# A change to a kernel

A Trainium2 kernel in Tile for eight cores. Each change is traced through the code before it is run; then its result is given, and at the end why.

## The inputs

From the reference program:

~~~python
kernel_name = 'mk_xattn_ffn_d2_seqx_r8_82fae3'
~~~

The reference program's inputs, by name, type and shape, before any split over the cores:

~~~text
x: bfloat16 [64, 128, 128]
ctx_1024: bfloat16 [64, 120, 128]
L0_xattn_W: bfloat16 [128, 128]
L0_xattn_b: bfloat16 [128]
L0_ffn_gate_w: bfloat16 [128, 8]
L0_ffn_sh_gate: bfloat16 [128, 256]
L0_ffn_sh_up: bfloat16 [128, 256]
L0_ffn_sh_down: bfloat16 [256, 128]
L0_ffn_rt_gate: bfloat16 [8, 128, 256]
L0_ffn_rt_up: bfloat16 [8, 128, 256]
L0_ffn_rt_down: bfloat16 [8, 256, 128]
L1_xattn_Wq: bfloat16 [128, 128]
L1_xattn_bq: bfloat16 [128]
L1_xattn_Wk: bfloat16 [128, 128]
L1_xattn_bk: bfloat16 [128]
L1_xattn_Wv: bfloat16 [128, 128]
L1_xattn_bv: bfloat16 [128]
L1_ffn_W_in: bfloat16 [2040, 128]
L1_ffn_b_in: bfloat16 [2040]
L1_ffn_W_out: bfloat16 [128, 2040]
~~~

## The kernel

This version passes the check below.

~~~python
import numpy as np
from concourse import mybir
from concourse.libnrt import PhysicalAddress, get_dma_mask_from_physical, logical_to_physical_core_id
N_GROUPS = 2
GT = 4
M = 120
BIG = 2.0**30
def input_shard_spec():
    s = (("core_a", "core_b", "hbm"), None, None)
    return {"x": s, "ctx_1024": s}
def _tree_tables():
    inner = np.zeros((128, 128), np.float32)
    leaf = np.zeros((128, 128), np.float32)
    for n in range(255):
        col = inner[:, n] if n < 127 else leaf[:, n - 127]
        k, rights = n, 0
        while k:
            up, right = (k - 1) // 2, (k - 1) % 2
            col[up] = BIG if right else -BIG
            rights += right
            k = up
        col[127] = -BIG * rights
    return inner, leaf
def kernel(tc, ins, outs):
    nc = tc.nc
    f32, bf16, fp16 = mybir.dt.float32, mybir.dt.bfloat16, mybir.dt.float16
    Act, Alu, AX = mybir.ActivationFunctionType, mybir.AluOpType, mybir.AxisListType
    out = outs[0]
    V, S, T, G = nc.vector, nc.scalar, nc.tensor, nc.gpsimd
    tree_i, tree_l = _tree_tables()
    sel = np.zeros((128, 8, 128), np.float32)
    for e in range(8):
        sel[e, e, :] = 1.0
    np_bf, np_h = mybir.dt.np(bf16), mybir.dt.np(fp16)
    eye = np.eye(128, dtype=np.float32)
    ident_dram = nc.inline_tensor(eye.astype(np_bf), name="ident")
    identh_dram = nc.inline_tensor(eye.astype(np_h), name="identh")
    tri_dram = nc.inline_tensor(np.concatenate([tree_i, tree_l], axis=1).astype(np_bf), name="tri")
    sel_dram = nc.inline_tensor(sel.reshape(128, 1024).astype(np_bf), name="sel")
    rank8 = np.tile(8.0 - np.arange(8, dtype=np.float32), (128, 4, 1))
    rank_dram = nc.inline_tensor(rank8.reshape(128, 32), name="rank8")
    import contextlib
    with contextlib.ExitStack() as stack:
        wp = stack.enter_context(tc.sbuf_pool(name="weights", bufs=1))
        sp = stack.enter_context(tc.sbuf_pool(name="work", bufs=2))
        pp = stack.enter_context(tc.psum_pool(name="psum", bufs=4))
        ps = stack.enter_context(tc.psum_pool(name="psum_small", bufs=2))
        pa = stack.enter_context(tc.psum_pool(name="psum_acc", bufs=2))
        xin = [wp.tile([128, GT, 128], bf16, name=f"xin{g}") for g in range(2)]
        ctx = [wp.tile([M, GT, 132], bf16, name=f"ctx{g}") for g in range(2)]
        ident = wp.tile([128, 128], bf16, name="ident")
        idh = wp.tile([128, 128], fp16, name="idh")
        w0 = wp.tile([128, 128], bf16, name="w0")
        vecs = wp.tile([128, 3], bf16, name="vecs")
        wqkv = wp.tile([128, 3, 128], bf16, name="wqkv")
        bv4 = wp.tile([1, 512], bf16, name="bv4")
        gw = wp.tile([128, 8], bf16, name="gw")
        sel_t = wp.tile([128, 1024], bf16, name="sel_t")
        tri = wp.tile([128, 256], bf16, name="tri")
        rank = wp.tile([128, 4, 8], f32, name="rank")
        shg = wp.tile([128, 256], bf16, name="shg")
        shu = wp.tile([128, 256], bf16, name="shu")
        shd = wp.tile([128, 2, 128], bf16, name="shd")
        rtg = wp.tile([128, 8, 256], bf16, name="rtg")
        rtu = wp.tile([128, 8, 256], bf16, name="rtu")
        rtd = wp.tile([128, 16, 128], bf16, name="rtd")
        win_i = wp.tile([128, 8, 128], bf16, name="win_i")
        win_l = wp.tile([128, 8, 128], bf16, name="win_l")
        wout = wp.tile([128, 2040], bf16, name="wout")
        bin8 = wp.tile([128, 256], bf16, name="bin8")
        G.memset(bin8[:], 0.0)
        def load(q, dst, src):
            q.dma_start(out=dst, in_=src)
        def load_x(q, g):
            src = ins["x"][4 * g : 4 * g + 4].rearrange("(q c) (k s) h -> (c k) q (s h)", c=2, s=2)
            load(q, xin[g][:].rearrange("p (q s) h -> p q (s h)", s=2), src)
        def load_ctx(q, g):
            load(q, ctx[g][:, :, 0:128], ins["ctx_1024"][4 * g : 4 * g + 4].rearrange("b m h -> m b h"))
        Q = nc.sync
        load_x(Q, 0)
        load_ctx(S, 0)
        load(Q, ident[:], ident_dram[:, :])
        load(S, w0[:], ins["L0_xattn_W"][:, :])
        load(Q, idh[:], identh_dram[:, :])
        load(Q, vecs[:, 0:1], ins["L0_xattn_b"].rearrange("(h o) -> h o", o=1))
        load_x(Q, 1)
        load_ctx(Q, 1)
        load(Q, gw[:], ins["L0_ffn_gate_w"][:, :])
        load(Q, rank[:], rank_dram[:, :].rearrange("p (a b) -> p a b", a=4))
        load(Q, sel_t[:], sel_dram[:, :])
        load(Q, shg[:], ins["L0_ffn_sh_gate"][:, :])
        load(Q, shu[:], ins["L0_ffn_sh_up"][:, :])
        load(Q, rtg[:], ins["L0_ffn_rt_gate"].rearrange("e h i -> h e i"))
        load(Q, rtu[:], ins["L0_ffn_rt_up"].rearrange("e h i -> h e i"))
        load(Q, shd[:], ins["L0_ffn_sh_down"].rearrange("(c i) h -> i c h", c=2))
        load(Q, rtd[:], ins["L0_ffn_rt_down"].rearrange("e (c i) h -> i (e c) h", c=2))
        for i, k in enumerate(("L1_xattn_bq", "L1_xattn_bk")):
            load(Q, vecs[:, i + 1 : i + 2], ins[k].rearrange("(h o) -> h o", o=1))
        for i, k in enumerate(("L1_xattn_Wq", "L1_xattn_Wk", "L1_xattn_Wv")):
            load(Q, wqkv[:, i, :], ins[k][:, :])
        bv_src = ins["L1_xattn_bv"].rearrange("(o h) -> o h", o=1).unsqueeze(1).broadcast_to([1, 4, 128])
        load(Q, bv4[:].rearrange("p (a b) -> p a b", a=4), bv_src)
        wv = ins["L1_ffn_W_in"].rearrange("(p n) d -> n p d", p=8)
        load(Q, win_i[0:127], wv[0:127])
        load(Q, win_l[:], wv[127:255])
        load(Q, wout[:], ins["L1_ffn_W_out"][:, :])
        load(Q, bin8[0:8, 0:255], ins["L1_ffn_b_in"].rearrange("(p n) -> p n", p=8))
        load(Q, tri[:], tri_dram[:, :])
        tri_i = tri[:, 0:128]
        tri_l = tri[:, 128:256]
        mhalf = wp.tile([128, GT], f32, name="mhalf")
        G.memset(mhalf[:], -0.5)
        for g in range(2):
            G.memset(ctx[g][:, :, 128:129], 1.0)
        def psum(pool, dt=f32, n=512):
            return pool.tile([128, n], dt, name="ps" if pool is ps else "pb")
        ctxT = [wp.tile([128, 4 * M], bf16, name=f"ctxT{g}") for g in range(2)]
        cwT = [wp.tile([128, 4 * M], fp16, name=f"cwT{g}") for g in range(2)]
        b0rep = wp.tile([128, 128], bf16, name="b0rep")
        bqrep = wp.tile([128, 128], fp16, name="bqrep")
        bk32 = wp.tile([128, 1], f32, name="bk32")
        wqT = wp.tile([128, 128], bf16, name="wqT")
        kpT = [wp.tile([128, 4 * M], fp16, name=f"kpT{g}") for g in range(2)]
        mT = [wp.tile([128, 4 * M], fp16, name=f"mT{g}") for g in range(2)]
        vp = [wp.tile([M, 4, 132], fp16, name=f"vp{g}") for g in range(2)]
        hots = [wp.tile([128, GT, 128], bf16, name=f"hot{g}") for g in range(2)]
        pTs = [wp.tile([M, 2, 320], fp16, name=f"pT{i}") for i in range(4)]
        for i in range(4):
            G.memset(pTs[i][:], 0.0)
        for g in range(2):
            G.memset(vp[g][:, :, 128:129], 1.0)
            G.memset(hots[g][:], 0.0)
        def prep_l0(g, pool):
            t = psum(pool, bf16, 1024)
            for b in range(4):
                T.transpose(t[:, b * M : (b + 1) * M], ctx[g][:, b, 0:128], ident[0:M, 0:M])
            S.copy(out=ctxT[g][:], in_=t[:, 0 : 4 * M])
            if g == 0:
                V.tensor_copy(out=b0rep[:], in_=vecs[:, 0:1].broadcast_to([128, 128]))
            t = psum(pool)
            T.matmul(t[:, 0 : 4 * M], w0[:], ctxT[g][:], start=True, stop=True)
            S.copy(out=cwT[g][:], in_=t[:, 0 : 4 * M])
        scale = float(1.0 / np.sqrt(np.float32(128.0)))
        ones = wp.tile([1, M], bf16, name="ones")
        G.memset(ones[:], 1.0)
        def prep_l1(g, pool):
            if g == 0:
                V.tensor_copy(out=bqrep[:], in_=vecs[:, 1:2].broadcast_to([128, 128]))
                V.tensor_scalar(out=bk32[:], in0=vecs[:, 2:3], scalar1=scale, scalar2=None, op0=Alu.mult)
                t = psum(pool, bf16, 1024)
                T.transpose(t[:, 0:128], wqkv[:, 0, :], ident[:])
                S.copy(out=wqT[:], in_=t[:, 0:128])
            t = psum(pool)
            T.matmul(t[:, 0 : 4 * M], wqkv[:, 1, :], ctxT[g][:], start=True, stop=True)
            S.activation(out=kpT[g][:], in_=t[:, 0 : 4 * M], func=Act.Identity, bias=bk32[:], scale=scale)
            t = psum(pool)
            T.matmul(t[:, 0 : 4 * M], wqT[:], kpT[g][:], start=True, stop=True)
            S.copy(out=mT[g][:], in_=t[:, 0 : 4 * M])
            t = psum(pool)
            T.matmul(t[0:M, :], ones[:], bv4[:], start=True, stop=False, skip_group_check=True)
            for j in range(4):
                T.matmul(
                    t[0:M, j * 128 : j * 128 + 128], ctxT[g][:, j * M : (j + 1) * M], wqkv[:, 2, :],
                    start=False, stop=True, skip_group_check=True,
                )
            S.copy(out=vp[g][:, :, 0:128], in_=t[0:M, :].rearrange("p (a b) -> p a b", a=4))
        wiT = wp.tile([128, 8, 128], bf16, name="wiT")
        wlT = wp.tile([128, 8, 128], bf16, name="wlT")
        woTi = wp.tile([128, 8, 128], bf16, name="woTi")
        woTl = wp.tile([128, 8, 128], bf16, name="woTl")
        G.memset(wiT[:, :, 127:128], 0.0)
        G.memset(woTi[:], 0.0)
        thr = wp.tile([128, 8], f32, name="thr")
        bin_i = wp.tile([128, 8], f32, name="bin_i")
        bin_l = wp.tile([128, 8], f32, name="bin_l")
        G.memset(thr[:], -1.0)
        G.memset(bin_i[:], 0.0)
        def prep_tree(pool):
            t = psum(pool, bf16, 1024)
            for p in range(8):
                T.transpose(t[:, p * 128 : p * 128 + 127], win_i[0:127, p, :], ident[0:127, 0:127])
            S.copy(out=wiT[:, :, 0:127], in_=t[:].rearrange("p (a b) -> p a b", a=8)[:, :, 0:127])
            t = psum(pool, bf16, 1024)
            for p in range(8):
                T.transpose(t[:, p * 128 : p * 128 + 128], win_l[:, p, :], ident[:])
            S.copy(out=wlT[:].rearrange("p a b -> p (a b)"), in_=t[:])
            t = psum(pool, bf16, 1024)
            for p in range(8):
                T.transpose(t[0:127, p * 128 : p * 128 + 128], wout[:, p * 255 : p * 255 + 127], ident[:])
            S.copy(out=woTi[0:127].rearrange("p a b -> p (a b)"), in_=t[0:127])
            t = psum(pool, bf16, 1024)
            for p in range(8):
                T.transpose(t[:, p * 128 : p * 128 + 128], wout[:, p * 255 + 127 : p * 255 + 255], ident[:])
            S.copy(out=woTl[:].rearrange("p a b -> p (a b)"), in_=t[:])
            t = psum(pool, bf16, 1024)
            T.transpose(t[0:127, 0:128], bin8[:, 0:127], ident[:])
            T.transpose(t[:, 128:256], bin8[:, 127:255], ident[:])
            V.tensor_scalar(out=thr[0:127], in0=t[0:127, 0:8], scalar1=-1.0, scalar2=None, op0=Alu.mult)
            V.tensor_copy(out=bin_i[0:127], in_=t[0:127, 0:8])
            V.tensor_copy(out=bin_l[:], in_=t[:, 128:136])
        group = [0]
        def tile(shape, dt, name):
            big = name in ("mk", "xe", "x1", "x2", "x3", "hotT", "xs", "xsT")
            return sp.tile(shape, dt, name=f"{name}_{group[0]}", bufs=1 if big else 6 if name == "ae" else 2)
        def layernorm(src, xn):
            st = tile([128, 2, 6], f32, "st")
            mv = tile([128, 2, 2], f32, "mv")
            for j in range(2):
                V.bn_stats(out=st[:, j, :], in_=src[j])
            for j in range(2):
                V.bn_aggr(out=mv[:, j, :], in_=st[:, j, :])
            rs = tile([128, 2], f32, "rs")
            ve = tile([128, 2], f32, "ve")
            V.tensor_scalar_add(out=ve[:], in0=mv[:, :, 1], scalar1=1e-5)
            G.tensor_tensor(out=rs[:], in0=ve[:], in1=mhalf[:, 0:2], op=Alu.pow)
            for j in range(2):
                V.tensor_scalar(
                    out=xn[j], in0=src[j], scalar1=mv[:, j, 0:1], scalar2=rs[:, j : j + 1],
                    op0=Alu.subtract, op1=Alu.mult,
                )
        def transposed(xn, xT, pool):
            t = psum(pool, fp16, 256)
            for j in range(2):
                T.transpose(t[:, j * 128 : j * 128 + 128], xn[j], idh[:])
            S.copy(out=xT, in_=t[:])
        def pair(t, q):
            return [t[:, 2 * q + j, :] for j in range(2)]
        def normed_T(g, x, pool):
            group[0] = g
            xn = tile([128, GT, 128], fp16, "xn")
            xT = tile([128, 512], fp16, "xT")
            for q in range(2):
                layernorm(pair(x, q), pair(xn, q))
                transposed(pair(xn, q), xT[:, 256 * q : 256 * q + 256], pool)
            return xn, xT
        def att_pair(g, q, src, keyT, biasT, repl, vals, res, pool):
            group[0] = g
            xn = tile([128, 2, 128], fp16, "axn")
            layernorm(src, [xn[:, j, :] for j in range(2)])
            yield
            group[0] = g
            t = psum(pool, fp16, 256)
            tv = t[:].rearrange("p (c s k) -> p c s k", c=2, s=2)
            for s in range(2):
                T.transpose(tv[:, :, s, :], xn[:, s, :], idh[:])
            xT = tile([128, 256], fp16, "axT")
            S.copy(out=xT[:], in_=t[:])
            yield
            group[0] = g
            sc = psum(pool, f32, 256)
            for c in range(2):
                o = sc[:, c * 128 : c * 128 + M]
                m = slice((2 * q + c) * M, (2 * q + c + 1) * M)
                T.matmul(o, xT[:, c * 128 : c * 128 + 128], keyT[g][:, m], start=True, stop=False)
                T.matmul(o, repl[:], biasT[g][:, m], start=False, stop=True)
            sc3 = sc[:].rearrange("p (a b) -> p a b", a=2)
            mx = tile([128, 2], f32, "mx")
            V.tensor_reduce(out=mx[:], in_=sc3[:, :, 0:M], axis=AX.X, op=Alu.max, negate=True)
            pr = tile([128, 2, 128], fp16, "pr")
            for c in range(2):
                S.activation(out=pr[:, c, 0:M], in_=sc3[:, c, 0:M], func=Act.Exp, bias=mx[:, c : c + 1])
            yield
            group[0] = g
            t = psum(pool, fp16, 256)
            for c in range(2):
                T.transpose(t[0:M, c * 128 : c * 128 + 128], pr[:, c, 0:M], idh[:])
            pT = pTs[2 * g + q]
            S.copy(
                out=pT[:, :, 0:256].rearrange("p c (s n) -> p c s n", s=2)[:, :, :, 0:64],
                in_=t[0:M, :].rearrange("p (c s k) -> p c s k", c=2, s=2),
            )
            pTf = pT[:].rearrange("p c n -> p (c n)")
            yield
            group[0] = g
            o = psum(pool)
            for s in range(2):
                for c in range(2):
                    T.matmul(
                        o[:, s * 256 : s * 256 + 129], pTf[:, c * 256 + s * 128 : c * 256 + s * 128 + 128],
                        vals[g][:, 2 * q + c, 0:129], start=c == 0, stop=c == 1,
                    )
            o3 = o[:].rearrange("p (a b) -> p a b", a=2)
            ri = tile([128, 2], f32, "ri")
            V.reciprocal(out=ri[:], in_=o3[:, :, 128])
            for s in range(2):
                V.scalar_tensor_tensor(
                    out=res[:, 2 * q + s, :], in0=o3[:, s, 0:128], scalar=ri[:, s : s + 1], in1=src[s],
                    op0=Alu.mult, op1=Alu.add,
                )
            yield
        def attention(g, x, keyT, biasT, repl, vals, name, pool):
            group[0] = g
            res = tile([128, GT, 128], f32, name)
            pairs = [att_pair(g, q, pair(x, q), keyT, biasT, repl, vals, res, pool) for q in range(2)]
            for _ in zip(*pairs):
                pass
            return res
        def glu(gp, up, name):
            th = tile([128, 512], fp16, "th")
            S.activation(out=th[:], in_=gp[:], func=Act.Tanh, scale=0.5)
            a = tile([128, 512], f32, "ga")
            V.scalar_tensor_tensor(out=a[:], in0=th[:], scalar=1.0, in1=gp[:], op0=Alu.add, op1=Alu.mult)
            r = tile([128, 512], bf16, name)
            V.scalar_tensor_tensor(out=r[:], in0=a[:], scalar=0.5, in1=up[:], op0=Alu.mult, op1=Alu.mult)
            return r
        def moe_head(g, x, pool):
            xn, xT = normed_T(g, x, pool)
            lg = psum(pool)
            for j in range(GT):
                T.matmul(lg[:, 8 * j : 8 * j + 8], xT[:, j * 128 : j * 128 + 128], gw[:], start=True, stop=True)
            l3 = lg[:, 0:32].rearrange("p (a b) -> p a b", a=GT)
            top = tile([128, GT], f32, "top")
            V.tensor_reduce(out=top[:], in_=l3, axis=AX.X, op=Alu.max)
            eq = tile([128, GT, 8], f32, "eq")
            V.tensor_tensor(out=eq[:], in0=l3, in1=top[:].unsqueeze(2).broadcast_to([128, GT, 8]), op=Alu.is_ge)
            V.tensor_tensor(out=eq[:], in0=eq[:], in1=rank[:], op=Alu.mult)
            first = tile([128, GT], f32, "first")
            V.tensor_reduce(out=first[:], in_=eq[:], axis=AX.X, op=Alu.max)
            hot = hots[g]
            V.tensor_tensor(out=hot[:, :, 0:8], in0=eq[:], in1=first[:].unsqueeze(2).broadcast_to([128, GT, 8]), op=Alu.is_equal)
            sg = tile([128, GT], f32, "sg")
            S.activation(out=sg[:], in_=top[:], func=Act.Tanh, scale=0.5)
            V.tensor_scalar(out=sg[:], in0=sg[:], scalar1=0.5, scalar2=0.5, op0=Alu.mult, op1=Alu.add)
            xs = tile([128, GT, 128], fp16, "xs")
            for j in range(GT):
                V.tensor_scalar(out=xs[:, j, :], in0=xn[:, j, :], scalar1=sg[:, j : j + 1], scalar2=None, op0=Alu.mult)
            t = psum(pool, bf16, 1024)
            for j in range(GT):
                T.transpose(t[:, j * 128 : j * 128 + 128], hot[:, j, :], ident[:])
            hotT = tile([128, 512], bf16, "hotT")
            S.copy(out=hotT[:], in_=t[:, 0:512])
            xsT = tile([128, 512], fp16, "xsT")
            for q in range(2):
                transposed(pair(xs, q), xsT[:, 256 * q : 256 * q + 256], pool)
            return xT, xsT, hotT
        def moe_body(g, x, heads):
            group[0] = g
            xT, xsT, hotT = heads
            mk = tile([128, 8, 512], bf16, "mk")
            xe = tile([128, 8, 512], fp16, "xe")
            acc = pa.tile([128, 512], f32, name="acc")
            def down(a, w, first, last):
                for j in range(GT):
                    T.matmul(
                        acc[:, j * 128 : j * 128 + 128], a[:, j * 128 : j * 128 + 128], w,
                        start=first and j == 0, stop=last, skip_group_check=True,
                    )
            acts = []
            for c in range(2):
                gp, up = psum(pp), psum(pp)
                cs = slice(128 * c, 128 * c + 128)
                T.matmul(gp[:], shg[:, cs], xT[:], start=True, stop=True)
                T.matmul(up[:], shu[:, cs], xT[:], start=True, stop=True)
                acts.append(glu(gp, up, "act"))
            for e in range(8):
                t = psum(pp)
                T.matmul(t[:], sel_t[:, e * 128 : e * 128 + 128], hotT[:], start=True, stop=True)
                S.copy(out=mk[:, e, :], in_=t[:])
                (G if e % 4 == 3 else V).tensor_tensor(out=xe[:, e, :], in0=xsT[:], in1=mk[:, e, :], op=Alu.mult)
            for c in range(2):
                down(acts[c], shd[:, c, :], c == 0, False)
            yield
            group[0] = g
            for c in range(2):
                gp, up = psum(pp), psum(pp)
                cs = slice(128 * c, 128 * c + 128)
                for e in range(8):
                    T.matmul(gp[:], rtg[:, e, cs], xe[:, e, :], start=e == 0, stop=e == 7)
                for e in range(8):
                    T.matmul(up[:], rtu[:, e, cs], xe[:, e, :], start=e == 0, stop=e == 7)
                a = glu(gp, up, "act")
                for e in range(8):
                    ae = tile([128, 512], bf16, "ae")
                    (G if e % 4 == 3 else V).tensor_tensor(out=ae[:], in0=a[:], in1=mk[:, e, :], op=Alu.mult)
                    down(ae, rtd[:, 2 * e + c, :], False, c == 1 and e == 7)
            res = tile([128, GT, 128], f32, "x2")
            V.tensor_tensor(out=res[:].rearrange("p a b -> p (a b)"), in0=acc[:], in1=x[:].rearrange("p a b -> p (a b)"), op=Alu.add)
            x2[g] = res
            yield
        def tree(g, x, xT, dst):
            group[0] = g
            acc = pa.tile([128, 512], f32, name="acc")
            for p in range(8):
                pool = ps if p % 3 == 2 else pp
                li, ll = psum(pool), psum(pool)
                T.matmul(li[:], wiT[:, p, :], xT[:], start=True, stop=False, skip_group_check=True)
                T.matmul(ll[:], wlT[:, p, :], xT[:], start=True, stop=False)
                dec = tile([128, 512], bf16, "dec")
                V.tensor_scalar(out=dec[:], in0=li[:], scalar1=thr[:, p : p + 1], scalar2=None, op0=Alu.is_gt)
                T.matmul(li[:], tri_i, dec[:], start=False, stop=True, skip_group_check=True)
                T.matmul(ll[:], tri_l, dec[:], start=False, stop=True)
                ai = tile([128, 512], bf16, "ai")
                al = tile([128, 512], bf16, "al")
                S.activation(out=ai[:], in_=li[:], func=Act.Silu, bias=bin_i[:, p : p + 1])
                S.activation(out=al[:], in_=ll[:], func=Act.Silu, bias=bin_l[:, p : p + 1])
                for q, (a, w) in enumerate(((ai, woTi), (al, woTl))):
                    for j in range(GT):
                        T.matmul(
                            acc[:, j * 128 : j * 128 + 128], a[:, j * 128 : j * 128 + 128], w[:, p, :],
                            start=p == 0 and q == 0 and j == 0, stop=p == 7 and q == 1, skip_group_check=True,
                        )
            V.tensor_tensor(out=dst.rearrange("p a b -> p (a b)"), in0=acc[:], in1=x[:].rearrange("p a b -> p (a b)"), op=Alu.add)
        mine = [wp.tile([128, 4, 128], bf16, name=f"mine{g}") for g in range(2)]
        every = [wp.tile([128, 8, 512], bf16, name=f"every{g}") for g in range(2)]
        ov = out.rearrange("(r g q c) (k s) h -> g r (c k) q (s h)", r=8, g=2, q=2, s=2)
        def to_rank0(cc, g):
            ET = mybir.EngineType
            for arm in tc.SwitchCoreId([ET.Pool, ET.SP], n=256):
                rank = arm.logical % 8
                base = arm.logical - rank
                phys = [logical_to_physical_core_id(base + r, arm.node_id_4, trn_type="TRN2") for r in range(8)]
                masks = [get_dma_mask_from_physical(phys[r], phys[0]) for r in range(8)]
                if rank == 0:
                    nc.sync.dma_start(out=ov[g, 0], in_=mine[g][:].rearrange("p (q s) h -> p q (s h)", q=2))
                    cc.wait_entry_barrier(synchronizes=[every[g][:]])
                    cc.wait_inc(cc.sems[g], sum(m.bit_count() for m in masks[1:]), acquire=[every[g][:]])
                    for r in range(1, 8):
                        nc.sync.dma_start(out=ov[g, r], in_=every[g][:, r, :].rearrange("p (q n) -> p q n", q=2))
                else:
                    pa = PhysicalAddress.from_phys(phys[0], node_id=arm.node_id_4)
                    cc.remote_dma(
                        every[g][:, rank, :], mine[g][:].rearrange("p b h -> p (b h)"), remote_sem=cc.sems[g],
                        pid=pa.pnc, routing_id=pa.rid, dma_engine_mask=masks[rank],
                    )
        def att0(g, pool):
            return attention(g, xin[g], cwT, ctxT, b0rep, ctx, "x1", pool)
        def att1(g, x, pool):
            return attention(g, x, mT, kpT, bqrep, vp, "x3", pool)
        x2 = [None] * 2
        prep_l0(0, pp)
        x1 = [att0(0, pp)]
        prep_l0(1, ps)
        x1.append(att0(1, ps))
        body0 = moe_body(0, x1[0], moe_head(0, x1[0], pp))
        next(body0)
        body1 = moe_body(1, x1[1], moe_head(1, x1[1], ps))
        next(body0)
        prep_l1(0, ps)
        prep_l1(1, ps)
        prep_tree(ps)
        x3 = [att1(0, x2[0], ps)]
        next(body1)
        next(body1)
        xT = [normed_T(0, x3[0], ps)[1]]
        x3.append(att1(1, x2[1], ps))
        with tc.collective(replica_groups=[list(range(8))], shared_outs=[e[:] for e in every], sems=2) as cc:
            for g in range(2):
                if g == 1:
                    xT.append(normed_T(1, x3[1], ps)[1])
                tree(g, x3[g], xT[g], mine[g][:])
                to_rank0(cc, g)
~~~

## The check

Each version is built for the chip and then run in the instruction-level simulator with its race detector on. The run must end, and the outputs must be finite and agree with the reference within bounds. A version can fail by a data race, a semaphore race, a deadlock, NaN or inf, wrong values, a read of memory that it has not written, or a refusal by the build. The simulator fills memory that was never written with NaN and refuses most reads of bytes that still belong to an earlier tile. Tile gives a tile its slot at its first write; tiles of one tag take their slots in the order in which the code first writes them, while other ready work may be reordered; a deadlock over slots is found when the kernel is built.

## Change 1, to the kernel above

~~~diff
--- before.py
+++ after.py
@@ -68,7 +68,6 @@
         win_l = wp.tile([128, 8, 128], bf16, name="win_l")
         wout = wp.tile([128, 2040], bf16, name="wout")
         bin8 = wp.tile([128, 256], bf16, name="bin8")
-        G.memset(bin8[:], 0.0)
         def load(q, dst, src):
             q.dma_start(out=dst, in_=src)
         def load_x(q, g):
@@ -104,7 +103,6 @@
         load(Q, win_i[0:127], wv[0:127])
         load(Q, win_l[:], wv[127:255])
         load(Q, wout[:], ins["L1_ffn_W_out"][:, :])
-        load(Q, bin8[0:8, 0:255], ins["L1_ffn_b_in"].rearrange("(p n) -> p n", p=8))
         load(Q, tri[:], tri_dram[:, :])
         tri_i = tri[:, 0:128]
         tri_l = tri[:, 128:256]
@@ -112,6 +110,16 @@
         G.memset(mhalf[:], -0.5)
         for g in range(2):
             G.memset(ctx[g][:, :, 128:129], 1.0)
+        marks = {}
+        def mark(name, ins):
+            marks[name] = ins.ins
+            return ins
+        def after(ins, name):
+            tc.add_manual_dep(
+                ins.ins, marks[name].name,
+                mybir.DependencyInfo(mybir.DependencyClass.NoSync, mybir.DependencyReason.DATA), reason=name,
+            )
+            return ins
         def psum(pool, dt=f32, n=512):
             return pool.tile([128, n], dt, name="ps" if pool is ps else "pb")
         ctxT = [wp.tile([128, 4 * M], bf16, name=f"ctxT{g}") for g in range(2)]
@@ -125,15 +133,26 @@
         vp = [wp.tile([M, 4, 132], fp16, name=f"vp{g}") for g in range(2)]
         hots = [wp.tile([128, GT, 128], bf16, name=f"hot{g}") for g in range(2)]
         pTs = [wp.tile([M, 2, 320], fp16, name=f"pT{i}") for i in range(4)]
-        for i in range(4):
+        for i in range(2):
             G.memset(pTs[i][:], 0.0)
-        for g in range(2):
-            G.memset(vp[g][:, :, 128:129], 1.0)
-            G.memset(hots[g][:], 0.0)
+        def late_memsets():
+            for i in range(2, 4):
+                after(G.memset(pTs[i][:], 0.0), "pow01")
+            for g in range(2):
+                after(G.memset(hots[g][:], 0.0), "pow01")
+                after(G.memset(vp[g][:, :, 128:129], 1.0), "pow01")
+            after(G.memset(bin8[:], 0.0), "pow01")
+            load(Q, bin8[0:8, 0:255], ins["L1_ffn_b_in"].rearrange("(p n) -> p n", p=8))
+            after(G.memset(woTi[:], 0.0), "pow01")
+            after(G.memset(wiT[:, :, 127:128], 0.0), "pow01")
+            after(G.memset(thr[:], -1.0), "pow01")
+            after(G.memset(bin_i[:], 0.0), "pow01")
         def prep_l0(g, pool):
             t = psum(pool, bf16, 1024)
             for b in range(4):
-                T.transpose(t[:, b * M : (b + 1) * M], ctx[g][:, b, 0:128], ident[0:M, 0:M])
+                i = T.transpose(t[:, b * M : (b + 1) * M], ctx[g][:, b, 0:128], ident[0:M, 0:M])
+                if g == 1:
+                    after(i, "sc01")
             S.copy(out=ctxT[g][:], in_=t[:, 0 : 4 * M])
             if g == 0:
                 V.tensor_copy(out=b0rep[:], in_=vecs[:, 0:1].broadcast_to([128, 128]))
@@ -168,13 +187,9 @@
         wlT = wp.tile([128, 8, 128], bf16, name="wlT")
         woTi = wp.tile([128, 8, 128], bf16, name="woTi")
         woTl = wp.tile([128, 8, 128], bf16, name="woTl")
-        G.memset(wiT[:, :, 127:128], 0.0)
-        G.memset(woTi[:], 0.0)
         thr = wp.tile([128, 8], f32, name="thr")
         bin_i = wp.tile([128, 8], f32, name="bin_i")
         bin_l = wp.tile([128, 8], f32, name="bin_l")
-        G.memset(thr[:], -1.0)
-        G.memset(bin_i[:], 0.0)
         def prep_tree(pool):
             t = psum(pool, bf16, 1024)
             for p in range(8):
@@ -202,22 +217,26 @@
         def tile(shape, dt, name):
             big = name in ("mk", "xe", "x1", "x2", "x3", "hotT", "xs", "xsT")
             return sp.tile(shape, dt, name=f"{name}_{group[0]}", bufs=1 if big else 6 if name == "ae" else 2)
-        def layernorm(src, xn):
+        def layernorm(src, xn, key=None, behind=None):
             st = tile([128, 2, 6], f32, "st")
             mv = tile([128, 2, 2], f32, "mv")
             for j in range(2):
-                V.bn_stats(out=st[:, j, :], in_=src[j])
+                i = V.bn_stats(out=st[:, j, :], in_=src[j])
+                if behind:
+                    after(i, behind)
             for j in range(2):
                 V.bn_aggr(out=mv[:, j, :], in_=st[:, j, :])
             rs = tile([128, 2], f32, "rs")
             ve = tile([128, 2], f32, "ve")
             V.tensor_scalar_add(out=ve[:], in0=mv[:, :, 1], scalar1=1e-5)
-            G.tensor_tensor(out=rs[:], in0=ve[:], in1=mhalf[:, 0:2], op=Alu.pow)
+            i = G.tensor_tensor(out=rs[:], in0=ve[:], in1=mhalf[:, 0:2], op=Alu.pow)
+            mark("pow" + str(key), i)
             for j in range(2):
-                V.tensor_scalar(
+                i = V.tensor_scalar(
                     out=xn[j], in0=src[j], scalar1=mv[:, j, 0:1], scalar2=rs[:, j : j + 1],
                     op0=Alu.subtract, op1=Alu.mult,
                 )
+                mark("xn" + str(key), i)
         def transposed(xn, xT, pool):
             t = psum(pool, fp16, 256)
             for j in range(2):
@@ -233,10 +252,10 @@
                 layernorm(pair(x, q), pair(xn, q))
                 transposed(pair(xn, q), xT[:, 256 * q : 256 * q + 256], pool)
             return xn, xT
-        def att_pair(g, q, src, keyT, biasT, repl, vals, res, pool):
+        def att_pair(g, q, src, keyT, biasT, repl, vals, res, pool, first):
             group[0] = g
             xn = tile([128, 2, 128], fp16, "axn")
-            layernorm(src, [xn[:, j, :] for j in range(2)])
+            layernorm(src, [xn[:, j, :] for j in range(2)], f"{g}{q}" if first else None, "xn01" if first and g == 1 else None)
             yield
             group[0] = g
             t = psum(pool, fp16, 256)
@@ -252,7 +271,8 @@
                 o = sc[:, c * 128 : c * 128 + M]
                 m = slice((2 * q + c) * M, (2 * q + c + 1) * M)
                 T.matmul(o, xT[:, c * 128 : c * 128 + 128], keyT[g][:, m], start=True, stop=False)
-                T.matmul(o, repl[:], biasT[g][:, m], start=False, stop=True)
+                i = T.matmul(o, repl[:], biasT[g][:, m], start=False, stop=True)
+                mark(f"sc{g}{q}", i)
             sc3 = sc[:].rearrange("p (a b) -> p a b", a=2)
             mx = tile([128, 2], f32, "mx")
             V.tensor_reduce(out=mx[:], in_=sc3[:, :, 0:M], axis=AX.X, op=Alu.max, negate=True)
@@ -291,7 +311,7 @@
         def attention(g, x, keyT, biasT, repl, vals, name, pool):
             group[0] = g
             res = tile([128, GT, 128], f32, name)
-            pairs = [att_pair(g, q, pair(x, q), keyT, biasT, repl, vals, res, pool) for q in range(2)]
+            pairs = [att_pair(g, q, pair(x, q), keyT, biasT, repl, vals, res, pool, name == "x1") for q in range(2)]
             for _ in zip(*pairs):
                 pass
             return res
@@ -429,9 +449,11 @@
         x2 = [None] * 2
         prep_l0(0, pp)
         x1 = [att0(0, pp)]
+        head0 = moe_head(0, x1[0], pp)
+        late_memsets()
         prep_l0(1, ps)
         x1.append(att0(1, ps))
-        body0 = moe_body(0, x1[0], moe_head(0, x1[0], pp))
+        body0 = moe_body(0, x1[0], head0)
         next(body0)
         body1 = moe_body(1, x1[1], moe_head(1, x1[1], ps))
         next(body0)
~~~

### Trace

1. Hunks in order.
 - The early `G.memset(bin8[:], 0.0)` is removed.
 - The load of `bin8[0:8, 0:255]` leaves the load list.
 - New helpers `marks`, `mark` and `after` add NoSync edges.
 - The setup memsets of `pTs[2]`, `pTs[3]`, both `vp` ones columns and both `hots` move into `late_memsets`. That function also takes the `bin8` memset and load, `woTi`, `wiT`, `thr` and `bin_i`.
 - The group 1 transposes in `prep_l0` get an edge to `sc01`.
 - The early memsets of `wiT`, `woTi`, `thr` and `bin_i` are removed.
 - `layernorm` gains `key` and `behind`. `att_pair` gains `first` and marks `sc{g}{q}`. `attention` passes `name == "x1"`.
 - At the bottom, `moe_head(0, ...)` moves ahead of `late_memsets()`, `prep_l0(1, ps)` and `att0(1, ps)`.
 - No pool, tag, bank or collective semaphore changes shape.

2. Helper names. Are the marks set before they are used? `x1 = [att0(0, pp)]` runs `att_pair` for g=0, q=0 and q=1 with `first` true. `layernorm` gets the key `f"{g}{q}"`, so it sets `pow00`, `xn00`, `pow01` and `xn01`; the third stage sets `sc00` and `sc01`. All of this is traced before `late_memsets()` and `prep_l0(1, ps)`. Calls without a key write only `powNone` and `xnNone`. The parameter `ins` in `mark` and `after` is local to each, so `load(Q, bin8[0:8, 0:255], ins["L1_ffn_b_in"]...)` still sees the kernel's inputs. No name is missing.

3. Edges. Can a cycle form? Each edge goes from a later traced instruction to an earlier one. The memsets and `pow01` are both on `G`, the group 1 transposes and `sc01` are both on `T`, and the group 1 `bn_stats` and `xn01` are both on `V`. An edge pointing backwards matches the traced order. No semaphore is added by hand. No cycle arises here.

4. `bin8`. The memset covers 128 partitions by 256 columns, then the load covers partitions 0 to 7, columns 0 to 254. In the new order the memset is traced first and the load second, so the write-after-write dependency orders them. The first reader is `T.transpose(t[0:127, 0:128], bin8[:, 0:127], ident[:])` in `prep_tree`, called well after `late_memsets()`. Every byte is written by then.

5. `woTi`, `wiT`, `thr`, `bin_i`. The tiles are created before `late_memsets()` is called, so the closures resolve. `prep_tree(ps)` comes later and overwrites `woTi[0:127]`, `wiT[:, :, 0:127]`, `thr[0:127]` and `bin_i[0:127]`, which leaves partition 127 or column 127 at the memset value. The order memset, partial overwrite, read in `tree` is kept.

6. `pTs`. The index is `2 * g + q`. Group 0 uses 0 and 1, and those are still cleared at setup by `for i in range(2)`. Group 1 uses 2 and 3, first in `att0(1, ps)`, which follows `late_memsets()`. The zero gaps at columns 64 to 127, 192 to 255 and beyond are therefore in place before the matmuls on `pTf`.

7. `vp`. The copies into `vp[g][:, :, 0:128]` happen in `prep_l1`, and column 128 is set in `late_memsets()`. The reader `vals[g][:, 2 * q + c, 0:129]` with `vp` first appears in `att1(0, ...)`. Both writes precede it.

8. `hots`. Who writes columns 8 to 127 of `hots[0]` before they are read? The call order is `head0 = moe_head(0, x1[0], pp)` and only then `late_memsets()`. Inside `moe_head` for g=0, `hot = hots[g]`, and the sole write is `V.tensor_tensor(out=hot[:, :, 0:8], ...)`. It fills 8 of 128 columns in each of the 4 blocks. Next comes `T.transpose(t[:, j * 128 : j * 128 + 128], hot[:, j, :], ident[:])` for j = 0, 1, 2, 3, which reads all 128 columns, 120 of them unwritten. The setup memset that used to fill them is gone, since `G.memset(hots[g][:], 0.0)` now stands later in program order.

9. Could the late memset be scheduled ahead of those transposes all the same? Its edge to `pow01` only keeps it from going early. Traced after a write and reads of `hots[0]`, it carries write-after-write and write-after-read dependencies, so it waits for the transposes to finish. On every schedule the transposes come first.

10. Consequence by numbers. `hots[0]` lies in the `bufs=1` weights pool under its own name, so no earlier tile owned those bytes; the simulator's fill there is NaN. After the transpose of block j, PSUM rows 0 to 7 hold the one-hot and rows 8 to 127 hold NaN. `S.copy(out=hotT[:], in_=t[:, 0:512])` carries 120 rows of NaN into `hotT`.

11. Do the zero rows of `sel_t` shield the result? For e=0, `T.matmul(t[:], sel_t[:, 0:128], hotT[:])` contracts over all 128 partitions. Rows 8 to 127 of `sel_t` are 0.0, and 0 times NaN is NaN, so every element of `t` is NaN. The same holds for e=4 and e=7. `mk` becomes NaN, then `xe`, the routed `gp` and `up`, each `ae`, `acc`, and `x2[0]`. From there `mine[0]` and the output rows of group 0 follow.

12. Group 1. `moe_head(1, ...)` is called after `late_memsets()`, so `hots[1]` is cleared before its 8 columns are written. This half is clean.

13. Slots of the moved head. `hotT_0`, `xsT_0` and `xs_0` have one buffer each, and `xT_0` has two. Only group 0 code uses those tags, and between the head and `moe_body(0, ...)` only group 1 work is traced. The head's `pb` tiles are read out by its own copies and reductions, so the four slots come free. No slot deadlock is visible.

14. Weighing. The one fault is the uncleared columns 8 to 127 of `hots[0]`, certain on every schedule. Nothing refuses the build and no access is unordered. The bytes never belonged to another tile, so they hold the NaN fill, and the read meets no refusal over an earlier owner. The forecast is NaN, first in the transposed one-hot, then in the group 0 output; reporting it as an unwritten read is the next likeliest outcome.

Verdict before the run: it produces NaN or inf (chance of passing: 3 in 100).

### Result

The version produced NaN or inf.

~~~text
concourse.bass_interp.WorkerFailure: Worker process crashed during simulation: 1 (exit code 1), 2 (exit code 1), 3 (exit code 1), 4 (exit code 1), 5 (exit code 1), 6 (exit code 1), 7 (exit code 1), 8 (exit code 1)
Worker 1 raised bass_rust.NonfiniteError: pb_347 has 61440 nan elements, 93.75%
(The other workers' errors are in this exception's `raised`, and on stderr.)
~~~

## Trying a fix

Steps 8 to 10 found this fault. All 8 workers crashed; worker 1 names `pb_347`, likely the head's transpose PSUM tile. Its read `t[:, 0:512]` holds 128 x 512 = 65536 elements, of which rows 8 to 127 give 120 x 512 = 61440, exactly 93.75%.

~~~diff
--- before.py
+++ after.py
@@ -450,6 +450,6 @@
         prep_l0(0, pp)
         x1 = [att0(0, pp)]
+        late_memsets()
         head0 = moe_head(0, x1[0], pp)
-        late_memsets()
         prep_l0(1, ps)
         x1.append(att0(1, ps))
~~~

With `late_memsets()` traced first, `hots[0]` is cleared before the write of its 8 columns, and the transposes wait for both. `pow01` is already marked by `att0(0, pp)`, so the edges still point backwards and the memsets stay late. No tile, bank or slot count changes. The other moved memsets keep preceding their readers. The remaining risk is a second fault in the reordered head or group 1 work that the NaN hid; none shows in the code. Chance of passing: 93 in 100.

The patched version passed the check.

The pass bears out that clearing `hots[0]` ahead of the head's write removes the fault, and the check found no second one; no run of the patched version on a chip is shown. The patch cures the fault and keeps every `pow01` edge. It gives up tracing group 0's head ahead of the late memsets. Clearing `hots[0]` at setup and leaving only `hots[1]` late was another place to mend it.

## Why change 1 failed

The check states the deciding rule: the simulator fills never-written memory with NaN. Before the change, the setup loop cleared both `hots` tiles ahead of any head.

The rows of `sel` that meet the stray values are zero, so finite leftover bytes add nothing; leftovers that encode NaN or infinity would not cancel, which is not run. The message is the simulator's; no run on a chip is shown.

The trace in hindsight. One slip that changes nothing: step 13 says that only group 1 work is traced between the head and `moe_body(0, ...)`, but `late_memsets()` stands there too and writes `hots[0]`, `vp[0]` and shared tiles; it takes none of the tags that step 13 lists. Step 8 decided the case, and step 9 closed the remaining way out.

The result points to the place that step 10 named and settles step 14's doubt between NaN and a report of an unwritten read. The run stopped there, so step 11's spread through `mk` and `acc` to the output was not run. The trace named no second fault, and the patched version passed with the edges of step 3 and the late memsets of steps 4 to 7 in place.

To carry over. When a setup memset is moved into a function called later, list each buffer it clears and find, in call order, the first read of any byte that no other write has filled by then, above all where the only other write fills a few columns, as with `hot[:, :, 0:8]`.
